# A change to a kernel

A Trainium2 kernel in Tile for eight cores. Each change is traced through the code before it is run; then its result is given, and at the end why.

## The inputs

From the reference program:

~~~python
kernel_name = 'mk_macaron_d1_jaxref_r8_a9ba8a'
_drawn_inputs = setup_float32
def setup_float32(seed: int=0):
    np.random.seed(seed)
    _w = jnp.asarray
    def _L0_attn_setup():
        import jax, jax.numpy as jnp
        import numpy as np
        NUM_HEADS = 16
        key = jax.random.key(0)
        x = jax.random.normal(key, (4, 256, 128), dtype=jnp.float32)
        return {'x': x}
    _L0_attn_in = _L0_attn_setup()
    def _L0_ffn_setup():
        import jax, jax.numpy as jnp
        import numpy as np
        D_MODEL = 128
        NUM_EXPERTS = 8
        TOP_K = 2
        B, S = (4, 256)
        key = jax.random.key(0)
        ks = jax.random.split(key, 7)
        scale_in = 1.0 / np.sqrt(D_MODEL)
        scale_hid = 1.0 / np.sqrt(2 * D_MODEL)
        return {'x': jax.random.normal(ks[0], (B, S, D_MODEL), dtype=jnp.float32), 'Wg': jax.random.normal(ks[1], (D_MODEL, NUM_EXPERTS), dtype=jnp.float32) * scale_in, 'bg': jnp.zeros((NUM_EXPERTS,), dtype=jnp.float32), 'W1': jax.random.normal(ks[2], (NUM_EXPERTS, D_MODEL, 2 * D_MODEL), dtype=jnp.float32) * scale_in, 'b1': jnp.zeros((NUM_EXPERTS, 2 * D_MODEL), dtype=jnp.float32), 'W2': jax.random.normal(ks[3], (NUM_EXPERTS, 2 * D_MODEL, D_MODEL), dtype=jnp.float32) * scale_hid, 'b2': jnp.zeros((NUM_EXPERTS, D_MODEL), dtype=jnp.float32)}
    _L0_ffn_in = _L0_ffn_setup()
    _d = {'L0_attn_x': _L0_attn_in['x'], 'L0_ffn_Wg': _L0_ffn_in['Wg'], 'L0_ffn_bg': _L0_ffn_in['bg'], 'L0_ffn_W1': _L0_ffn_in['W1'], 'L0_ffn_b1': _L0_ffn_in['b1'], 'L0_ffn_W2': _L0_ffn_in['W2'], 'L0_ffn_b2': _L0_ffn_in['b2']}
    _x0 = _d['L0_attn_x']
    _d['L0_attn_x'] = jax.random.normal(jax.random.fold_in(jax.random.key(0), 1), (16, 512, 128), dtype=_x0.dtype)
    del _x0
    return _d
def setup_float32(seed=0):
    import zlib
    import numpy as np
    out = dict(_drawn_inputs(seed))
    spreads = {'L0_ffn_bg': (0.0, 0.1), 'L0_ffn_b1': (0.0, 0.1), 'L0_ffn_b2': (0.0, 0.1)}
    factors = {}
    for name, (base, spread) in spreads.items():
        noise = np.random.default_rng([zlib.crc32(name.encode()), seed]).standard_normal(out[name].shape)
        drawn = base * np.exp(spread * noise) if base else spread * noise
        out[name] = jnp.asarray(drawn.astype(out[name].dtype))
    for name, factor in factors.items():
        out[name] = (out[name] * factor).astype(out[name].dtype)
    return out
def setup_inputs():
    return {k: jnp.asarray(v).astype(jnp.bfloat16) for k, v in setup_float32(0).items()}
~~~

## The kernel

This version passes the check below.

~~~python
import numpy as np
import ml_dtypes
import concourse.bass as bass
from concourse import mybir
BF = mybir.dt.bfloat16
F32 = mybir.dt.float32
AF = mybir.ActivationFunctionType
OP = mybir.AluOpType
AX = mybir.AxisListType
P = 128
NE = 8
NH = 16
SHIFT = 40.0
GUARD = 72.0
WARM = 30
def input_shard_spec():
    return {"L0_attn_x": (("core_a", "core_b", "hbm"), None, None)}
def _constants():
    ident = np.eye(P, dtype=np.float32)
    center = np.eye(P, dtype=np.float32)
    center[P - 1, :] = -1.0
    center[:, P - 1] = 0.0
    mean = np.full((P, P), -1.0 / 512.0, dtype=np.float32)
    last = np.zeros((P, P), dtype=np.float32)
    last[0, P - 1] = 1.0
    d = np.arange(P) % 32
    cols = np.zeros((P, 2), dtype=np.float32)
    cols[:, 0] = np.where(d < 8, GUARD / 0.5, 0.0)
    cols[:, 1] = d == 9
    return np.concatenate([ident, center, mean, last, cols], axis=1).astype(ml_dtypes.bfloat16)
def kernel(tc, ins, outs):
    nc = tc.nc
    x_in, out = ins["L0_attn_x"], outs[0]
    cst_dram = nc.inline_tensor(_constants(), name="cst")
    NCST = P * 4 + 2
    import contextlib
    with contextlib.ExitStack() as es:
        es.enter_context(tc.block(schedule_with_timeline_sim=True))
        cp = es.enter_context(tc.sbuf_pool(name="const", bufs=1))
        wk = es.enter_context(tc.sbuf_pool(name="work", bufs=2))
        sm = es.enter_context(tc.sbuf_pool(name="small", bufs=4))
        ep = es.enter_context(tc.sbuf_pool(name="e", bufs=1))
        ps_z = es.enter_context(tc.psum_pool(name="ps_z", bufs=2))
        ps_f = es.enter_context(tc.psum_pool(name="ps_f", bufs=1))
        ps_m = es.enter_context(tc.psum_pool(name="ps_m", bufs=1))
        dp = es.enter_context(tc.tile_pool(name="dram", bufs=2, space=bass.MemoryType.DRAM))
        sc_es = contextlib.ExitStack()
        ps_sc = sc_es.enter_context(tc.psum_pool(name="ps_sc", bufs=2))
        x0 = cp.tile([P, 4, P], BF, name="x0")
        nc.sync.dma_start(out=x0[:], in_=x_in[0, :, :].rearrange("(p k) d -> p k d", k=4))
        wgr = cp.tile([P, NE], BF, name="wgr")
        nc.sync.dma_start(out=wgr[:], in_=ins["L0_ffn_Wg"][:, :])
        x1in = cp.tile([P, 4, P], BF, name="x1in")
        nc.sync.dma_start(out=x1in[:], in_=x_in[1, :, :].rearrange("(p k) d -> p k d", k=4))
        bgr = cp.tile([1, NE], BF, name="bgr")
        nc.sync.dma_start(out=bgr[:], in_=ins["L0_ffn_bg"][:].rearrange("(o e) -> o e", o=1))
        cst = cp.tile([P, NCST], BF, name="cst")
        nc.scalar.dma_start(out=cst[:], in_=cst_dram[:, :])
        b1r = cp.tile([1, NE * 256], BF, name="b1r")
        nc.scalar.dma_start(out=b1r[:], in_=ins["L0_ffn_b1"][:, :].rearrange("(o e) h -> o (e h)", o=1))
        w1 = cp.tile([P, NE, 256], BF, name="w1")
        for q in range(2):
            nc.scalar.dma_start(out=w1[:, 4 * q : 4 * q + 4, :], in_=ins["L0_ffn_W1"][4 * q : 4 * q + 4, :, :].rearrange("e d h -> d e h"))
        b2 = cp.tile([P, P], BF, name="b2")
        nc.vector.memset(b2[:], 0.0)
        nc.sync.dma_start(out=b2[0:NE, :], in_=ins["L0_ffn_b2"][:, :])
        w2 = cp.tile([P, NE, 2, P], BF, name="w2")
        nc.sync.dma_start(out=w2[:], in_=ins["L0_ffn_W2"][:, :, :].rearrange("e (p c) d -> p e (c d)", c=2))
        xs_in = [x0, x1in]
        eps = cp.tile([P, 1], F32, name="eps")
        nc.vector.memset(eps[:], 1e-5)
        nshift = cp.tile([P, 1], F32, name="nshift")
        nc.vector.memset(nshift[:], -SHIFT)
        mhalf = cp.tile([P, 4, 1], F32, name="mhalf")
        nc.gpsimd.memset(mhalf[:], -0.5)
        ident = cst[:, 0:P]
        center = cst[:, P : 2 * P]
        ones = cst[:, 2 * P : 3 * P]
        lastrow = cst[0:1, 3 * P : 4 * P]
        gcols = cp.tile([P, 2], F32, name="gcols")
        nc.gpsimd.tensor_copy(gcols[:], cst[:, 4 * P : 4 * P + 2])
        hot = cp.tile([P, 1], BF, name="hot")
        nc.gpsimd.memset(hot[:], 1.0)
        ident32 = cp.tile([P, P], F32, name="ident32")
        nc.scalar.copy(ident32[:], ident)
        nc.scalar.preload_act_table_set("natural_log_exp_and_others")
        xa_s, cx_s = [], []
        for i in range(3):
            v = cp.tile([P, 4, P], F32, name=f"xa{i}")
            nc.gpsimd.memset(v[:, :, P - 1 : P], 1.0)
            xa_s.append(v)
            v = cp.tile([P, 4, P], BF, name=f"cx{i}")
            nc.gpsimd.memset(v[:], 0.0)
            cx_s.append(v)
        turn = [0]
        warm = cp.tile([P, 256], BF, name="warm")
        nc.vector.memset(warm[:], 0.0)
        def warm_up(n):
            w = ps_z.tile([P, 256], F32, tag="z", name="w")
            for _ in range(n):
                nc.tensor.matmul(w[:], lhsT=warm[:, 0:P], rhs=warm[:, 0:256], start=True, stop=True)
        def fill(n):
            w = ps_z.tile([P, 512], F32, tag="z", name="w")
            for _ in range(n):
                nc.tensor.matmul(w[:], lhsT=warm[:, 0:P], rhs=cst[:, 0:512], start=True, stop=True)
        wg = cp.tile([P, 2, NE], BF, name="wg")
        def prep_wg():
            t = ps_f.tile([P, NE], F32, tag="f", name="t")
            nc.tensor.matmul(t[:], lhsT=center, rhs=wgr[:], start=True, stop=False)
            nc.tensor.matmul(t[:], lhsT=lastrow, rhs=bgr[:], start=False, stop=True)
            nc.vector.tensor_copy(wg[:, 0, :], t[:])
            nc.vector.tensor_tensor(wg[:, 1, :], t[:], wg[:, 0, :], OP.subtract)
        w1c = cp.tile([P, NE, 2, P], BF, name="w1c")
        def prep_w1():
            for q in range(2):
                t = ps_sc.tile([P, 2, 512], F32, tag="sc", name="t")
                for i in range(2):
                    qq = 2 * q + i
                    nc.tensor.matmul(t[:, i, :], lhsT=center, rhs=w1[:, 2 * qq : 2 * qq + 2, :], start=True, stop=False)
                    nc.tensor.matmul(t[:, i, :], lhsT=lastrow, rhs=b1r[:, qq * 512 : qq * 512 + 512], start=False, stop=True)
                for i in range(2):
                    src = t[:, i, :].rearrange("q (e p c) -> q e c p", c=2, e=2)
                    dst = w1c[:, 4 * q + 2 * i : 4 * q + 2 * i + 2, :, :]
                    nc.scalar.copy(dst, src)
        xm = []
        va = cp.tile([P, 8, 4, 4, 32], BF, name="va")
        xhT = cp.tile([P, 8, 512], BF, name="xhT")
        mus = cp.tile([P, 8], F32, name="mus")
        over = cp.tile([P, 2], BF, name="over")
        def prep_attn_tiles():
            for g in range(4):
                nc.gpsimd.memset(va[:, 2 * g : 2 * g + 2], 0.0)
                nc.gpsimd.memset(va[:, 2 * g : 2 * g + 2, :, :, 8:9], 1.0)
            v = cp.tile([P, 4, 4, 512], BF, name="xm")
            for g in range(4):
                nc.gpsimd.memset(v[:, g], 0.0)
            xm.append(v)
        x1 = [cp.tile([P, 4, P], F32, name=f"x1_{b}") for b in range(2)]
        x2 = [cp.tile([P, 4, P], F32, name=f"x2_{b}") for b in range(2)]
        xo = [cp.tile([P, 4, P], BF, name=f"xo_{b}") for b in range(2)]
        def ln_stats(src, nk, pool_pow=False):
            st = sm.tile([P, nk, 6], F32, tag="st", name="st")
            mv = sm.tile([P, nk, 2], F32, tag="mv", name="mv")
            for k in range(nk):
                nc.vector.bn_stats(st[:, k, :], src[:, k, :])
            for k in range(nk):
                nc.vector.bn_aggr(mv[:, k, :], st[:, k, :])
            rs = sm.tile([P, nk, 1], F32, tag="rs", name="rs")
            if pool_pow:
                nc.gpsimd.tensor_scalar(out=rs[:], in0=mv[:, :, 1:2], scalar1=1e-5, scalar2=None, op0=OP.add)
                nc.gpsimd.tensor_tensor(rs[:], rs[:], mhalf[:, 0:nk, :], OP.pow)
            else:
                nc.scalar.activation(rs[:], mv[:, :, 1:2], AF.Ln, bias=eps[:])
                nc.scalar.activation(rs[:], rs[:], AF.Exp, scale=-0.5)
            return mv, rs
        def ffn_prep(src, tagp, busy=False, bcast=0):
            pool, tag = tagp
            nk = src.shape[1]
            N = nk * P
            mv, rs = ln_stats(src, nk, busy)
            i = turn[0] % 3
            turn[0] += 1
            xa, cx = xa_s[i], cx_s[i]
            for k in range(nk):
                nc.vector.tensor_scalar(out=xa[:, k, 0 : P - 1], in0=src[:, k, 0 : P - 1], scalar1=mv[:, k, 0:1], scalar2=rs[:, k, :], op0=OP.subtract, op1=OP.mult)
            pt = pool.tile([P, N], F32, tag=tag, name="pt")
            for k in range(nk):
                nc.tensor.transpose(pt[:, k * P : k * P + P], xa[:, k, :], ident32[:])
            xT = wk.tile([P, N], BF, tag="xT", name="xT", bufs=4)
            if busy:
                nc.vector.tensor_copy(xT[:], pt[:])
            else:
                nc.scalar.copy(xT[:], pt[:])
            xl = wk.tile([P, N], BF, tag="xl", name="xl")
            nc.vector.tensor_tensor(xl[:], pt[:], xT[:], OP.subtract)
            p = [xT]
            yield p
            lg = pool.tile([P, nk, NE], F32, tag=tag, name="lg")
            for k in range(nk):
                ks = slice(k * P, k * P + P)
                nc.tensor.matmul(lg[:, k, :], lhsT=xT[:, ks], rhs=wg[:, 0, :], start=True, stop=False)
                nc.tensor.matmul(lg[:, k, :], lhsT=xT[:, ks], rhs=wg[:, 1, :], start=False, stop=False)
                nc.tensor.matmul(lg[:, k, :], lhsT=xl[:, ks], rhs=wg[:, 0, :], start=False, stop=True)
            m8 = sm.tile([P, nk, 8], F32, tag="m8", name="m8")
            for k in range(nk):
                nc.vector.max(m8[:, k, :], lg[:, k, :])
            d = sm.tile([P, nk, NE], F32, tag="d", name="d")
            nc.vector.tensor_tensor(d[:], lg[:], m8[:, :, 0:1].to_broadcast([P, nk, NE]), OP.subtract)
            mk = sm.tile([P, nk, NE], F32, tag="mk", name="mk")
            nc.vector.tensor_tensor(mk[:], lg[:], m8[:, :, 1:2].to_broadcast([P, nk, NE]), OP.is_ge)
            ex = sm.tile([P, nk, NE], F32, tag="ex", name="ex")
            nc.scalar.activation(ex[:], d[:], AF.Exp)
            ew = sm.tile([P, nk, NE], F32, tag="ew", name="ew")
            nc.vector.tensor_tensor(ew[:], ex[:], mk[:], OP.mult)
            s = sm.tile([P, nk, 1], F32, tag="s", name="s")
            nc.vector.reduce_sum(s[:], ew[:], axis=AX.X)
            r = sm.tile([P, nk, 1], F32, tag="r", name="r")
            nc.vector.reciprocal(r[:], s[:])
            c32 = wk.tile([P, nk, NE], F32, tag="c32", name="c32", bufs=4)
            nc.vector.scalar_tensor_tensor(out=c32[:], in0=ew[:], scalar=0.5, in1=r[:].to_broadcast([P, nk, NE]), op0=OP.mult, op1=OP.mult)
            nc.vector.tensor_copy(cx[:, 0:nk, 0:NE], c32[:])
            p.extend([cx, c32])
            yield p
            ct = pool.tile([P, N], BF, tag=tag, name="ct")
            for k in range(nk):
                nc.tensor.transpose(ct[:, k * P : k * P + P], cx[:, k, :], ident)
            combT = wk.tile([P, N], BF, tag="combT", name="combT", bufs=4)
            nc.vector.tensor_copy(combT[:], ct[:])
            cb_all = None
            if bcast:
                cd = dp.tile([bcast, N], BF, tag="cd", name="cd")
                nc.gpsimd.dma_start(out=cd[:], in_=combT[NE - bcast : NE, :])
                cb_all = wk.tile([P, bcast, N], BF, tag="cball", name="cball", bufs=1)
                nc.gpsimd.dma_start(out=cb_all[:], in_=cd[:].rearrange("(o e) n -> o (e n)", o=1).to_broadcast([P, bcast * N]))
            p.extend([combT, cb_all])
            yield p
        class Ffn:
            def __init__(self, src, dst, prep, ytag, how, split=False):
                self.src, self.dst, self.prep, self.ytag, self.how = src, dst, prep, ytag, how
                self.nk = src.shape[1]
                self.split = split
                self.N = self.nk * P
                self.y = self.acc = None
                self.h = {}
                self.xe = {}
            def second(self, out_t, h, e, first, last):
                for k in range(self.nk):
                    for c in range(2):
                        nc.tensor.matmul(out_t[:, k, :], lhsT=h[:, c, k * P : k * P + P], rhs=w2[:, e, c, :], start=(first and c == 0), stop=(last and c == 1), skip_group_check=True)
            def z(self, e, zt, wide, eng, cs=(0, 1)):
                N, nk, how = self.N, self.nk, self.how[e]
                if 0 in cs:
                    self.cb(e)
                    self.h[e] = wk.tile([P, 2, N], BF, tag="h", name="h", bufs=4)
                xe, h = self.xe[e], self.h[e]
                w = 2 if wide else 1
                for c0 in range(0, 2, w):
                    if c0 not in cs:
                        continue
                    z = zt[0].tile([P, w, N], F32, tag=zt[1], name="z", bufs=2)
                    for c in range(w):
                        nc.tensor.matmul(z[:, c, :], lhsT=w1c[:, e, c0 + c, :], rhs=xe[:], start=True, stop=True)
                    hs = h[:, c0 : c0 + w, :]
                    if how == "s":
                        cbs = self.prep[4][:, e - NE + self.prep[4].shape[1], :]
                        nc.vector.scalar_tensor_tensor(out=hs, in0=z[:], scalar=0.0, in1=cbs.unsqueeze(1).to_broadcast([P, w, N]), op0=OP.max, op1=OP.mult)
                    elif eng == "v":
                        nc.vector.tensor_scalar(out=hs, in0=z[:], scalar1=0.0, scalar2=None, op0=OP.max)
                    else:
                        nc.scalar.activation(hs, z[:], AF.Relu)
            def cb(self, e):
                if e in self.xe:
                    return
                N, nk, how = self.N, self.nk, self.how[e]
                xe = self.prep[0]
                if how == "p":
                    cx = self.prep[1]
                    cb = ps_z.tile([P, N], BF, tag="z", name="cb")
                    for k in range(nk):
                        nc.tensor.transpose(cb[:, k * P : k * P + P], cx[:, k, e : e + 1].to_broadcast([P, P]), ident)
                    xt = xe
                    xe = wk.tile([P, N], BF, tag="xse", name="xse", bufs=6)
                    nc.vector.tensor_tensor(xe[:], xt[:], cb[:], OP.mult)
                self.xe[e] = xe
            def s(self, e, yt=None):
                yt = yt or (ps_z, "z")
                nk, how, h = self.nk, self.how[e], self.h.pop(e)
                if how == "a":
                    if self.acc is None:
                        self.acc = wk.tile([P, nk, P], F32, tag="acc", name="acc")
                    ye = yt[0].tile([P, nk, P], F32, tag=yt[1], name="ye")
                    self.second(ye, h, e, True, True)
                    for k in range(nk):
                        nc.vector.scalar_tensor_tensor(
                            out=self.acc[:, k, :], in0=ye[:, k, :], scalar=self.prep[2][:, k, e : e + 1],
                            in1=(self.src if e == 0 else self.acc)[:, k, :], op0=OP.mult, op1=OP.add)
                    return
                if self.y is None:
                    self.y = self.ytag[0].tile([P, nk, P], F32, tag=self.ytag[1], name="y")
                    combT = self.prep[3]
                    for k in range(nk):
                        nc.tensor.matmul(self.y[:, k, :], lhsT=combT[:, k * P : k * P + P], rhs=b2[:], start=(k == 0), stop=False, skip_group_check=True)
                self.second(self.y, h, e, False, e == NE - 1)
                if e == NE - 1 and self.split:
                    for k in range(self.nk):
                        nc.vector.tensor_tensor(self.dst[:, k, :], self.y[:, k, :], (self.src if self.acc is None else self.acc)[:, k, :], OP.add)
                elif e == NE - 1:
                    nc.vector.tensor_tensor(self.dst, self.y[:], self.src if self.acc is None else self.acc[:], OP.add)
        def attn_prep(b, tagp, tagq):
            pool, tag = tagp
            mv, rs = ln_stats(x1[b], 4, True)
            v = va[:, 4 * b : 4 * b + 4]
            for k in range(4):
                nc.vector.tensor_scalar(
                    out=v[:, :, k, :, 0:8], in0=x1[b][:, k, :].rearrange("p (g r d) -> p g r d", g=4, d=8),
                    scalar1=mv[:, k, 0:1], scalar2=rs[:, k, :], op0=OP.subtract, op1=OP.mult)
            sq = sm.tile([P, 4, 4, 4, 8], F32, tag="sq", name="sq", bufs=2)
            for k in range(4):
                nc.gpsimd.tensor_tensor(sq[:, :, k], v[:, :, k, :, 0:8], v[:, :, k, :, 0:8], OP.mult)
            mu = tagq[0].tile([P, 4], F32, tag=tagq[1], name="mu")
            for g in range(4):
                for k in range(4):
                    nc.tensor.matmul(mu[:, g : g + 1], lhsT=v[:, g, k].rearrange("p r c -> p (r c)"), rhs=ones[:, 0:1], start=(k == 0), stop=(k == 3))
            nc.vector.tensor_copy(mus[:, 4 * b : 4 * b + 4], mu[:])
            for gg in range(2):
                yield xhT
                pt = (tagp, tagq)[gg][0].tile([P, 2, 512], BF, tag=(tagp, tagq)[gg][1], name="pt")
                for g in range(2):
                    for k in range(4):
                        nc.tensor.transpose(pt[:, g, k * P : k * P + P], v[:, 2 * gg + g, k].rearrange("p r c -> p (r c)"), ident)
                for g in range(2):
                    gi = 4 * b + 2 * gg + g
                    nc.vector.tensor_scalar(out=xhT[:, gi, :], in0=pt[:, g, :], scalar1=mus[:, gi : gi + 1], scalar2=None, op0=OP.add)
            guard(b, sq)
            guard_mean(b)
            yield xhT
        def attn_prep0():
            mv, rs = ln_stats(x1[0], 4)
            yield 0
            v = va[:, 0:4]
            sq = sm.tile([P, 4, 4, 4, 8], F32, tag="sq", name="sq", bufs=2)
            for k in range(4):
                nc.vector.tensor_scalar(
                    out=v[:, :, k, :, 0:8], in0=x1[0][:, k, :].rearrange("p (g r d) -> p g r d", g=4, d=8),
                    scalar1=mv[:, k, 0:1], scalar2=rs[:, k, :], op0=OP.subtract, op1=OP.mult)
                nc.gpsimd.tensor_tensor(sq[:, :, k], v[:, :, k, :, 0:8], v[:, :, k, :, 0:8], OP.mult)
            n2 = sm.tile([P, 68], F32, tag="n2", name="n2", bufs=2)
            n2v = n2[:, 0:64].rearrange("p (g k r) -> p g k r", g=4, k=4)
            def norms(k0, k1):
                for k in range(k0, k1):
                    nc.vector.reduce_sum(n2v[:, :, k, :], sq[:, :, k], axis=AX.X)
            mu = ps_z.tile([P, 4], F32, tag="z", name="mu")
            for g in range(4):
                for k in range(4):
                    nc.tensor.matmul(mu[:, g : g + 1], lhsT=v[:, g, k].rearrange("p r c -> p (r c)"), rhs=ones[:, 0:1], start=(k == 0), stop=(k == 3))
            norms(0, 2)
            nc.vector.tensor_copy(mus[:, 0:4], mu[:])
            nc.vector.scalar_tensor_tensor(out=n2[:, 64:68], in0=mus[:, 0:4], scalar=gcols[:, 0:1], in1=mus[:, 0:4], op0=OP.mult, op1=OP.mult)
            norms(2, 4)
            top = sm.tile([P, 1], F32, tag="top", name="top", bufs=2)
            pts = []
            for gg in range(2):
                pool, tag = ((ps_m, "m"), (ps_z, "z"))[gg]
                pt = pool.tile([P, 2, 512], BF, tag=tag, name="pt")
                for g in range(2):
                    for k in range(4):
                        nc.tensor.transpose(pt[:, g, k * P : k * P + P], v[:, 2 * gg + g, k].rearrange("p r c -> p (r c)"), ident)
                pts.append(pt)
            for g in range(4):
                nc.vector.tensor_scalar(out=xhT[:, g, :], in0=pts[g // 2][:, g % 2, :], scalar1=mus[:, g : g + 1], scalar2=None, op0=OP.add)
                if g == 0:
                    nc.vector.reduce_max(top[:], n2[:], axis=AX.X)
                    yield 1
                    nc.vector.tensor_scalar(out=over[:, 0:1], in0=top[:], scalar1=GUARD, scalar2=None, op0=OP.is_gt)
                if g == 1:
                    yield 2
            yield 3
        n2s, flag = [], []
        def guard(b, sq):
            n2 = sm.tile([P, 68], F32, tag="n2", name="n2", bufs=2)
            nc.vector.reduce_sum(n2[:, 0:64], sq[:].rearrange("p g k r d -> p (g k r) d"), axis=AX.X)
            n2s.append(n2)
        def guard_mean(b):
            n2 = n2s[0]
            mb = mus[:, 4 * b : 4 * b + 4]
            nc.vector.scalar_tensor_tensor(out=n2[:, 64:68], in0=mb, scalar=gcols[:, 0:1], in1=mb, op0=OP.mult, op1=OP.mult)
            top = sm.tile([P, 1], F32, tag="top", name="top", bufs=2)
            nc.vector.reduce_max(top[:], n2[:], axis=AX.X)
            nc.vector.tensor_scalar(out=over[:, b : b + 1], in0=top[:], scalar1=GUARD, scalar2=None, op0=OP.is_gt)
        bias0 = cp.tile([P, 1], F32, name="bias0")
        def hold(tagp):
            t = tagp[0].tile([P, 1], F32, tag=tagp[1], name="t")
            nc.tensor.matmul(t[:], lhsT=ones, rhs=over[:, 0:1], start=True, stop=True)
            nc.vector.tensor_scalar(out=bias0[:], in0=t[:], scalar1=1e30, scalar2=-SHIFT, op0=OP.mult, op1=OP.add)
        def guard_flag(tagp):
            cnt = tagp[0].tile([1, 1], F32, tag=tagp[1], name="cnt")
            for b in range(2):
                nc.tensor.matmul(cnt[:], lhsT=over[:, b : b + 1], rhs=hot[:], start=(b == 0), stop=(b == 1))
            fl = cp.tile([1, 1], mybir.dt.int32, name="fl")
            nc.vector.tensor_copy(fl[:], cnt[:])
            flag.append(fl)
        def true_max():
            rv = nc.values_load(flag[0][0:1, 0:1], min_val=0, max_val=2 * P,
                                skip_runtime_bounds_check_because="a count of partitions, only compared with zero")
            with tc.If(rv > 0, preferred_fallthrough_block=False):
                sa = ep.tile([P, 8, 4, 4, 8], F32, tag="sa", name="sa")
                xq = ep.tile([P, 512], BF, tag="xq", name="xq")
                xi = ep.tile([P, 512], BF, tag="xi", name="xi")
                vi = ep.tile([P, 4, 4, 32], BF, tag="vi", name="vi")
                mi = sm.tile([P, 1], F32, tag="mi", name="mi", bufs=1)
                ex = ep.tile([P, 4, 512], BF, tag="sex", name="ex")
                po = ep.tile([P, 512], F32, tag="po", name="po")
                ai = sm.tile([P, 4, 4, 8], F32, tag="ai", name="ai", bufs=1)
                mx = sm.tile([P, 4, 4], F32, tag="mx", name="mx", bufs=1)
                rd = sm.tile([P, 4, 4, 1], F32, tag="srd", name="srd", bufs=1)
                with tc.For_i(0, 8, 1) as i:
                    nc.vector.tensor_copy(vi[:], va[:, bass.ds(i, 1)].squeeze(1))
                    nc.vector.tensor_copy(xi[:], xhT[:, bass.ds(i, 1), :].squeeze(1))
                    nc.vector.tensor_copy(mi[:], mus[:, bass.ds(i, 1)])
                    for r in range(4):
                        rows = slice(32 * r, 32 * r + 32)
                        for I in range(0, 4, 2):
                            sc = ps_sc.tile([P, 2, 512], F32, tag="sc", name="sc")
                            for j in range(2):
                                nc.tensor.matmul(sc[:, j, :], lhsT=xi[rows, (I + j) * P : (I + j) * P + P], rhs=xi[rows, :], start=True, stop=True)
                            nc.vector.reduce_max(mx[:, I : I + 2, r], sc[:], axis=AX.X)
                    nc.vector.tensor_scalar(out=vi[:, :, :, 9], in0=mx[:], scalar1=-1.0, scalar2=None, op0=OP.mult)
                    nc.vector.tensor_scalar(out=xi[:], in0=xi[:], scalar1=gcols[:, 1:2], scalar2=None, op0=OP.add)
                    pt = ps_m.tile([P, 512], BF, tag="m", name="pt")
                    for k in range(4):
                        nc.tensor.transpose(pt[:, k * P : k * P + P], vi[:, k].rearrange("p r c -> p (r c)"), ident)
                    nc.vector.tensor_scalar(out=xq[:], in0=pt[:], scalar1=mi[:], scalar2=None, op0=OP.add)
                    pv = ps_z.tile([P, 512], F32, tag="z", name="pv")
                    for r in range(4):
                        rows = slice(32 * r, 32 * r + 32)
                        for J in range(0, 4, 2):
                            sc = ps_sc.tile([P, 2, 512], F32, tag="sc", name="sc")
                            for j in range(2):
                                nc.tensor.matmul(sc[:, j, :], lhsT=xi[rows, (J + j) * P : (J + j) * P + P], rhs=xq[rows, :], start=True, stop=True)
                            nc.scalar.activation(ex[:, J : J + 2, :], sc[:], AF.Exp)
                        for j in range(4):
                            nc.tensor.matmul(pv[rows, :], lhsT=vi[:, j, r, :], rhs=ex[:, j, :], start=(j == 0), stop=(j == 3), skip_group_check=True)
                    nc.vector.tensor_copy(po[:], pv[:])
                    pt = ps_m.tile([P, 4, 4, 32], F32, tag="m", name="pt")
                    for k in range(4):
                        nc.tensor.transpose(pt[:, k].rearrange("p r c -> p (r c)"), po[:, k * P : k * P + P], ident32[:])
                    nc.vector.reciprocal(rd[:], pt[:, :, :, 8:9])
                    nc.vector.tensor_tensor(ai[:], pt[:, :, :, 0:8], rd[:].to_broadcast([P, 4, 4, 8]), OP.mult)
                    nc.vector.tensor_copy(sa[:, bass.ds(i, 1)].squeeze(1), ai[:])
                for b in range(2):
                    for k in range(4):
                        dst = x1[b][:, k, :].rearrange("p (g r d) -> p g r d", g=4, d=8)
                        nc.vector.tensor_tensor(dst, sa[:, 4 * b : 4 * b + 4, k], dst, OP.add)
                nc.vector.tensor_copy(x2[0][:, 3, :], x1[0][:, 3, :])
                nc.vector.memset(va[:, :, :, :, 0:8], 0.0)
                nc.vector.memset(xhT[:], 0.0)
        def mask(b, k0, k1):
            for r in range(4):
                rows = slice(32 * r, 32 * r + 32)
                nc.gpsimd.tensor_copy(xm[0][rows, :, r, k0 * P : k1 * P], xhT[rows, 4 * b : 4 * b + 4, k0 * P : k1 * P])
        def score(sc_ap, b, h, J, n0, n1, full):
            g, r = h // 4, 32 * (h % 4)
            xh = xhT[:, 4 * b : 4 * b + 4]
            if full:
                nc.tensor.matmul(sc_ap, lhsT=xm[0][:, g, h % 4, J * P : J * P + P], rhs=xh[:, g, n0 * P : n1 * P], start=True, stop=True)
            else:
                nc.tensor.matmul(sc_ap, lhsT=xh[r : r + 32, g, J * P : J * P + P], rhs=xh[r : r + 32, g, n0 * P : n1 * P], start=True, stop=True)
        def attn(b, res, rt):
            a3 = ep.tile([P, 4, 4, 4, P], BF, tag="a3", name="a3", bufs=2)
            a20 = [ep.tile([P, 4, 4, P], BF, tag=f"a20_{g}", name="a20") for g in range(4)]
            a1 = ep.tile([P, 4, 2, 4, P], BF, tag="a1", name="a1")
            t3 = ep.tile([P, 4, 3, 4, P], BF, tag="t3", name="t3")
            t2 = ep.tile([P, 4, 2, 4, P], BF, tag="t2", name="t2")
            t1 = ep.tile([P, 4, 1, 4, P], BF, tag="t1", name="t1")
            bias = bias0 if b == 0 else nshift
            def blk(J, I, h):
                g, r = h // 4, h % 4
                u, v = 2 * (g // 2) + r // 2, 2 * (r % 2) + g % 2
                if J == 3:
                    return a3[:, g, I, r, :]
                if J == 2 and I <= 2:
                    return a20[g][:, I, r, :]
                if J == 0 and I == 0:
                    return a20[g][:, 3, r, :]
                if J == 1 and I <= 1:
                    return a1[:, u, I, v, :]
                if I == 3:
                    return t3[:, g, J, r, :]
                if I == 2:
                    return t2[:, g, J, r, :]
                return t1[:, u, 0, v, :]
            res.append(blk)
            for u in range(NH // 2):
                sc = ps_sc.tile([P, 2, 4, P], F32, tag="sc", name="sc")
                for q in range(2):
                    score(sc[:, q, :, :], b, 2 * u + q, 3, 0, 4, u >= rt)
                if b == 0 and u == 0:
                    hold(Z)
                g, r = u // 2, 2 * (u % 2)
                nc.scalar.activation(a3[:, g, :, r : r + 2, :].rearrange("p i h c -> p h i c"), sc[:], AF.Exp, bias=bias[:])
                if u % 2 == 1:
                    nc.sync.dma_start_transpose(out=t3[:, g].rearrange("p i h c -> p (i h) c"), in_=a3[:, g, 0:3].rearrange("p i h c -> p (i h c)"))
                yield u
            for u in range(NH // 2):
                sc = ps_sc.tile([P, 2, 4, P], F32, tag="sc", name="sc")
                for q in range(2):
                    score(sc[:, q, 0:3, :], b, 2 * u + q, 2, 0, 3, True)
                    score(sc[:, q, 3, :], b, 2 * u + q, 0, 0, 1, True)
                g, r = u // 2, 2 * (u % 2)
                nc.scalar.activation(a20[g][:, :, r : r + 2, :].rearrange("p i h c -> p h i c"), sc[:], AF.Exp, bias=bias[:])
                if u % 2 == 1:
                    nc.sync.dma_start_transpose(out=t2[:, g].rearrange("p i h c -> p (i h) c"), in_=a20[g][:, 0:2].rearrange("p i h c -> p (i h c)"))
                yield u
            for u in range(NH // 4):
                sc = ps_sc.tile([P, 4, 2, P], F32, tag="sc", name="sc")
                hb = (u // 2) * 8 + (u % 2) * 2
                for gg in range(2):
                    for q in range(2):
                        score(sc[:, 2 * q + gg, :, :], b, hb + 4 * gg + q, 1, 0, 2, True)
                nc.scalar.activation(a1[:, u].rearrange("p i h c -> p h i c"), sc[:], AF.Exp, bias=bias[:])
                nc.sync.dma_start_transpose(out=t1[:, u].rearrange("p i h c -> p (i h) c"), in_=a1[:, u, 0].rearrange("p h c -> p (h c)"))
                yield u
        def attn_pv(b, blk, I, tagp):
            pv = tagp[0].tile([P, NH, 16], F32, tag=tagp[1], name="pv")
            for q in range(4):
                for h in range(4 * q, 4 * q + 4):
                    for j in range(4):
                        nc.tensor.matmul(pv[:, h, 0:9], lhsT=blk(j, I, h), rhs=va[:, 4 * b + h // 4, j, h % 4, 0:9], start=(j == 0), stop=(j == 3))
                if q < 3:
                    yield q
            rd = sm.tile([P, NH, 1], F32, tag="rd", name="rd")
            if b == 0:
                nc.vector.tensor_scalar(out=rd[:], in0=pv[:, :, 8:9], scalar1=1e-30, scalar2=None, op0=OP.max)
                nc.vector.reciprocal(rd[:], rd[:])
            else:
                nc.vector.reciprocal(rd[:], pv[:, :, 8:9])
            at = sm.tile([P, NH, 8], F32, tag="at", name="at")
            nc.vector.tensor_tensor(at[:], pv[:, :, 0:8], rd[:].to_broadcast([P, NH, 8]), OP.mult)
            nc.vector.tensor_tensor(x2[b][:, I, :], at[:].rearrange("p h d -> p (h d)"), x1[b][:, I, :], OP.add)
            yield 3
        def gather(every, b, k0, k1):
            n = (k1 - k0) * P
            src = xo[b][:, k0:k1, :].rearrange("p k d -> p (k d)")
            dst = every[:, :, b, k0 * P : k1 * P]
            with tc.collective(replica_groups=[list(range(8))], shared_outs=[dst], sems=1) as cc:
                (recv,) = cc.sems
                inc = cc.remote_dma_broadcast_einops(dst, src, remote_sem=recv, repeat="R p f -> S p R f")
                cc.wait_inc(recv, inc, acquire=[dst])
            nc.sync.dma_start(out=out[:, :, :].rearrange("(r b) (p k) d -> p b r k d", b=2, k=4)[:, b, :, k0:k1, :], in_=dst)
        F, M, Z, SC = (ps_f, "f"), (ps_m, "m"), (ps_z, "z"), (ps_sc, "sc")
        hp = tc.high_priority
        def run(g, n=99):
            r = None
            for _ in range(n):
                v = next(g, None)
                if v is None:
                    return r
                r = v
            return r
        def hrun(g, n=99):
            with hp():
                return run(g, n)
        p0, p1 = ffn_prep(xs_in[0][:], M), ffn_prep(xs_in[1][:], F, bcast=3)
        f = Ffn(xs_in[0][:], x1[0][:], run(p0, 1), M, "aapppppp", split=True)
        prep_wg()
        prep_w1()
        warm_up(WARM)
        blks = []
        with tc.manual_schedule(engines={mybir.EngineType.PE}):
            hrun(p0, 1)
            f.z(0, SC, False, "a")
            f.z(1, SC, True, "a")
            f1 = Ffn(xs_in[1][:], x1[1][:], run(p1, 1), F, "pppppsss")
            with hp():
                f.cb(2)
                f.cb(3)
            f.s(0, M)
            f.s(1, SC)
            f.z(2, SC, True, "a")
            hrun(p0, 1)
            run(p1, 1)
            f.cb(4)
            for e in range(3, NE):
                f.z(e, SC, True, "a")
                f.s(e - 1)
                if e + 2 < NE:
                    f.cb(e + 2)
                if e == 5:
                    run(p1, 1)
                if e == 6:
                    f1.cb(0)
            f1.cb(1)
            f1.cb(2)
            f.s(7)
            prep_attn_tiles()
        with tc.manual_schedule(engines={mybir.EngineType.PE, mybir.EngineType.Activation, mybir.EngineType.DVE}):
            f1.z(0, SC, True, "a")
            f1.z(1, SC, True, "a")
            pa = attn_prep0()
            run(pa, 1)
            f1.cb(3)
            f1.s(0)
            f1.z(2, SC, True, "a")
            f1.cb(4)
            f1.s(1)
            f1.z(3, SC, True, "a")
            run(pa, 1)
            f1.z(4, SC, True, "a")
            at = attn(0, blks, 4)
            run(pa, 1)
            run(at, 1)
            run(pa)
            f1.s(2)
            mask(0, 3, 4)
            mask(0, 0, 3)
        with tc.manual_schedule(engines={mybir.EngineType.PE}):
            pa = attn_prep(1, F, F)
            for u in range(20):
                if u > 0:
                    run(at, 1)
                for e, c in {1: [(5, 0)], 2: [(5, 1), (6, 0)], 3: [(6, 1)], 4: [(7, 0), (7, 1)]}.get(u, []):
                    f1.z(e, Z, False, "v", (c,))
                if 1 <= u < 6:
                    f1.s(2 + u)
                if u in (8, 9):
                    fill(1)
                if 10 <= u < 13:
                    hrun(pa, 1)
                if u == 11:
                    pv3 = attn_pv(0, blks[0], 3, M)
                if 11 <= u < 15:
                    hrun(pv3, 1)
                if u == 15:
                    pv2 = attn_pv(0, blks[0], 2, F)
                if u in (15, 16, 18):
                    hrun(pv2, 1)
                if u == 17:
                    guard_flag(M)
            fill(2)
        true_max()
        with tc.manual_schedule(engines={mybir.EngineType.PE}):
            mask(1, 3, 4)
            mask(1, 0, 3)
            at = attn(1, blks, 2)
            pv0, pv1, pv3 = attn_pv(0, blks[0], 0, F), attn_pv(0, blks[0], 1, F), None
            for u in range(20):
                run(at, 1)
                if u == 0:
                    fill(4)
                if u == 1:
                    hrun(pv2, 1)
                if 2 <= u < 6:
                    hrun(pv0, 1)
                if u in (7, 9, 11, 12):
                    hrun(pv1, 1)
                if u == 7:
                    pc = ffn_prep(x2[0][:, 2:4, :], M, busy=True)
                    fc = Ffn(x2[0][:, 2:4, :], xo[0][:, 2:4, :], hrun(pc, 1), M, "aapppppp")
                if u == 8:
                    fc.z(0, Z, True, "v")
                if u == 9:
                    hrun(pc, 1)
                    fc.z(1, Z, True, "v")
                if u == 11:
                    fc.s(0, M)
                if u == 12:
                    fc.cb(2)
                if u == 13:
                    fc.s(1, M)
                    fc.z(2, Z, True, "v")
                if u == 14:
                    hrun(pc, 1)
                    fc.cb(3)
                    pv3 = attn_pv(1, blks[1], 3, F)
                if u in (14, 16, 18):
                    hrun(pv3, 1)
                if u in (15, 17, 19):
                    e = (u - 11) // 2
                    fc.s(e)
                    fc.z(e + 1, Z, True, "v")
                    fc.cb(e + 2)
                if u == 18:
                    pd = ffn_prep(x2[0][:, 0:2, :], Z, busy=True)
                    fd = Ffn(x2[0][:, 0:2, :], xo[0][:, 0:2, :], hrun(pd, 1), None, "aapppppp")
            sc_es.close()
            ps_t = es.enter_context(tc.psum_pool(name="ps_t", bufs=1))
            A, B, ZZ = (ps_t, "pa"), (ps_t, "pb"), (ps_t, "zz")
            fd.ytag = A
            pa = ffn_prep(x2[1][:, 2:4, :], B)
            pb = ffn_prep(x2[1][:, 0:2, :], A)
            pvs = [pv3, None] + [g for I in (2, 0, 1) for g in [attn_pv(1, blks[1], I, F)] * 4 + [None] * 2]
            seq = [(fc, 5), (fc, 6), (fc, 7)] + [(fd, e) for e in range(NE)]
            i = 0
            while i < len(seq):
                for _ in range(2):
                    g = pvs.pop(0) if pvs else None
                    if g:
                        hrun(g, 1)
                if i == 0 or i == 4:
                    hrun(pd, 1)
                if i == 6:
                    fa = Ffn(x2[1][:, 2:4, :], xo[1][:, 2:4, :], hrun(pa, 1), B, "aapppppp")
                    seq += [(fa, e) for e in range(NE)]
                if i == 7 or i == 11:
                    hrun(pa, 1)
                if i == 13:
                    fb = Ffn(x2[1][:, 0:2, :], xo[1][:, 0:2, :], hrun(pb, 1), A, "aapppppp")
                    seq += [(fb, e) for e in range(NE)]
                if i == 14 or i == 18:
                    hrun(pb, 1)
                g, e = seq[i]
                if i + 2 < len(seq):
                    seq[i + 2][0].cb(seq[i + 2][1])
                if i + 1 < len(seq):
                    seq[i + 1][0].z(seq[i + 1][1], ZZ, True, "a")
                g.s(e)
                i += 1
        every = ep.tile([P, 8, 2, 512], BF, tag="a3", name="every", bufs=2)
        gather(every, 0, 0, 4)
        gather(every, 1, 2, 4)
        gather(every, 1, 0, 2)
~~~

## The check

Each version is built for the chip and then run in the instruction-level simulator with its race detector on. The run must end, and the outputs must be finite and agree with the reference within bounds. A version can fail by a data race, a semaphore race, a deadlock, NaN or inf, wrong values, a read of memory that it has not written, or a refusal by the build. The simulator fills memory that was never written with NaN and refuses most reads of bytes that still belong to an earlier tile. Tile gives a tile its slot at its first write; tiles of one tag take their slots in the order in which the code first writes them, while other ready work may be reordered; a deadlock over slots is found when the kernel is built.

## Change 1, to the kernel above

~~~diff
--- before.py
+++ after.py
@@ -598,24 +598,24 @@
             for u in range(20):
                 if u > 0:
                     run(at, 1)
-                for e, c in {1: [(5, 0)], 2: [(5, 1), (6, 0)], 3: [(6, 1)], 4: [(7, 0), (7, 1)]}.get(u, []):
-                    f1.z(e, Z, False, "v", (c,))
-                if 1 <= u < 6:
-                    f1.s(2 + u)
-                if u in (8, 9):
+                if u in (2, 4, 6):
+                    f1.z(4 + u // 2, Z, False, "v")
+                if u in (1, 3, 5, 7, 8):
+                    f1.s({1: 3, 3: 4, 5: 5, 7: 6, 8: 7}[u])
+                if u == 9:
                     fill(1)
-                if 10 <= u < 13:
+                if 14 <= u < 17:
                     hrun(pa, 1)
-                if u == 11:
+                if u == 10:
                     pv3 = attn_pv(0, blks[0], 3, M)
-                if 11 <= u < 15:
+                if 10 <= u < 14:
                     hrun(pv3, 1)
-                if u == 15:
-                    pv2 = attn_pv(0, blks[0], 2, F)
-                if u in (15, 16, 18):
+                if u == 17:
+                    pv2 = attn_pv(0, blks[0], 2, M)
+                if u >= 17:
                     hrun(pv2, 1)
-                if u == 17:
-                    guard_flag(M)
+                if u == 18:
+                    guard_flag(Z)
             fill(2)
         true_max()
         with tc.manual_schedule(engines={mybir.EngineType.PE}):
~~~

### Trace

1. The diff, hunk by hunk, all inside the `for u in range(20):` loop that precedes `true_max()`.
   - The table of half `f1.z` calls becomes `f1.z(4 + u // 2, Z, False, "v")` at u = 2, 4, 6. It touches tag "z" of `ps_z` and tag "h".
   - `f1.s(3..7)` moves from u = 1..5 to u = 1, 3, 5, 7, 8. It touches y in tag "f", x1[1] and h.
   - `fill(1)` runs at u = 9 only, in tag "z".
   - `pa` (`attn_prep(1, F, F)`) moves from u = 10..12 to 14..16. It touches tag "f", xhT, va, mus and over.
   - `pv3` stays in tag "m" and moves one trip earlier, to 10..13.
   - `pv2` starts at u = 17, changes from F to M, and is stepped at u = 17, 18, 19.
   - `guard_flag` goes to u = 18 and from M to Z.

2. The f1 calls by hand. Before the loop, z(0)..z(4) and s(0)..s(2) have been issued, so `f1.h` holds 3 and 4.
   - u=1: s(3). u=2: z(5). u=3: s(4). u=4: z(6). u=5: s(5). u=6: z(7). u=7: s(6). u=8: s(7).
   - Each `self.h.pop(e)` finds its entry.
   - `4 + u // 2` gives 5, 6, 7. With the default `cs=(0, 1)` both halves are written before the matching s.
   - Live h tiles never exceed two here, against `bufs=4`. For experts 5..7, how is "s", and `cbs` reads `self.prep[4]` at index e - 8 + 3 = 0, 1, 2. That list entry was appended by `run(p1, 1)` at e == 5 of the first block.

   The rewritten schedule feeds f1 correctly.

3. Does z in Z fit? `w = 1` and N = 512, so each z is [P,1,512] F32, one 2 KiB bank, and `ps_z` has two. Each is consumed by the vector `scalar_tensor_tensor` right after its matmul, with one PSUM input and SBUF `cbs`, legal for that engine. `fill` and the guard count come later in the same tag, and each is closed by its own readers or by its matmuls.

4. Is tag "f" free for `pa`? f1's y took it at s(0), through `yt = F`. Its last reader is `nc.vector.tensor_tensor(self.dst, self.y[:], ...)` inside s(7), at u = 8. `pa` first writes `mu` at u = 14. x1[1], which `ln_stats(x1[b], 4, True)` reads, is the output of that same add. The three steps at 14, 15, 16 cover: mu up to the first `yield xhT`; pt of gg = 0 up to the second; pt of gg = 1, then `guard`, `guard_mean` and the final yield. In tag "f", mu is read by `tensor_copy(mus...)` before the first pt, and each pt by its two `tensor_scalar` adds. Nothing stays open there.

5. Is over[:,1] written before `guard_flag`? `guard_mean(1)` writes `over[:, b : b + 1]` in the third step, u = 16. The matmuls reading `over` come at u = 18. cnt is [1,1] F32 in tag "z", read by `nc.vector.tensor_copy(fl[:], cnt[:])`. This closes, and `flag[0]` exists for `true_max`.

6. `pv3` at u = 10..13 takes four steps, so it runs to `yield 3`.
   - It needs a3 and t3, produced by attn's steps 0..7. Step u of `at` has run by loop trip u, since step 0 ran before the loop.
   - Tag "m" was last used by `pts[0]` of `attn_prep0`, whose readers are in `run(pa)` before this block.
   - After the fourth step, pv has been read by the `rd` and `at` instructions and can be released.

   So at u = 14 "m" is empty.

7. `pv2` now: `attn_pv(0, blks[0], 2, M)`. The generator creates pv at its first step, and yields after q = 0, 1 and 2. Condition `u >= 17` gives exactly three steps: u = 17 (heads 0..3), 18 (heads 4..7), 19 (heads 8..11). Data: I = 2 needs a3, a20 and t2, all issued by attn steps up to 15, so operands are in place. The fourth step, heads 12..15 and the reads of pv, has not run when the loop ends.

8. Where is that fourth step? In the next block: `if u == 1:` then `hrun(pv2, 1)`, after `true_max()`. The old code also left pv2 one step short, with steps at 15, 16, 18, but its pv sat in "f". The question is whether anything between needs "m".

9. Inside `true_max`, which is traced whatever the flag's value: `pt = ps_m.tile([P, 512], BF, tag="m", name="pt")`, first written by `nc.tensor.transpose(pt[:, k * P : k * P + P], ...)`, and later a second `ps_m.tile([P, 4, 4, 32], F32, tag="m", name="pt")`. Tag "f" is not used anywhere in that block; its PSUM tags are "sc", "z" and "m". `ps_m` was made with `bufs=1`. pv2's pv holds that sole slot from u = 17.

10. Can the last step of pv2 move ahead of the If to free the slot?
    - It reads `va[:, 4 * b + h // 4, j, h % 4, 0:9]` with h // 4 = 3. The If body ends with `nc.vector.memset(va[:, :, :, :, 0:8], 0.0)`, written earlier in the code, so those matmuls depend on the If.
    - Its final add also reads `x1[b][:, I, :]`, which the If updates through `dst`.
    - Its matmuls lie in a later `manual_schedule` block for PE, behind attn(1) scores that read xhT, memset in the If.
    - An If is scheduled as one unit, so nothing from after it interleaves with its body.

    So pt waits for the release of pv, the release waits for the fourth step, and the fourth step waits for the If that contains pt. That is a closed cycle.

11. Does the branch being untaken at run time break it? No: slots are assigned when the code is scheduled, and both pt tiles are part of that schedule. The fault is therefore met at build, regardless of the inputs.

12. The remaining places. `guard_flag(Z)` at u = 18 and `fill(2)` after the loop use "z", freed before the If takes pv there; cnt's copy precedes `values_load`. In the second block `pv0` takes "f", free after `pa`. `pc` at u = 7 takes "m", after the u = 1 step that would have ended pv2. These add no further suspicion.

13. Weighing. The f1 rearrangement, the later `pa`, the earlier `pv3` and the moved flag all close. The move of `pv2` from F to M leaves its tile open across `true_max`, which needs the only "m" slot twice. The cycle exists on every schedule and precedes any numerical result. The forecast is a deadlock over slots, reported when the kernel is built.

Verdict before the run: it deadlocks (chance of passing: 3 in 100).

### Result

The version deadlocked.

~~~text
concourse.bass_interp.DeadlockException: Deadlock detected!
Tile pt_1180 (needed by I-1120, BassTileConditionalBlock from kernel.py::385) is waiting for a slot of tag 'm' of pool 'ps_m' (bufs=1); all of that tag's slots are held by pv_1041.
If the tiles on a line above must be live at the same time, raise bufs= for their tag or give some of them another tag.
Core 0, ins I-1257, InstTensorCopy from kernel.py::440 deadlocked waiting for instruction I-1254, InstMemset from kernel.py::436 to complete in instruction I-1257
Core 0, ins I-1258, InstTensorCopy from kernel.py::440 deadlocked waiting for instruction I-1254, InstMemset from kernel.py::436 to complete in instruction I-1258
Core 0, ins I-1275, InstMatmult from kernel.py::447 deadlocked waiting for instruction I-1254, InstMemset from kernel.py::436 to complete in instruction I-1275
Core 0, ins I-1275, InstMatmult from kernel.py::447 deadlocked waiting for instruction
~~~

## Trying a fix

Steps 8 to 10 found it: pt_1180, needed by I-1120, wants the one slot of 'm' in 'ps_m', held by pv_1041, which is pv2's pv. The message is cut. pv2 needs a slot the If never takes, keeping its last step behind it: tag "f".

~~~diff
--- before.py
+++ after.py
@@ -612,5 +612,5 @@
                     hrun(pv3, 1)
                 if u == 17:
-                    pv2 = attn_pv(0, blks[0], 2, M)
+                    pv2 = attn_pv(0, blks[0], 2, F)
                 if u >= 17:
                     hrun(pv2, 1)
~~~

Tag "f" is empty once pa's last pt is read at u = 16, so pv2 can take it at u = 17 and hold it across the If, which uses only "sc", "z" and "m". Its fourth step at u = 1 precedes pv0's first write at u = 2. PSUM size is unchanged. The remaining risk is a second fault hidden in the rearranged f1, pa or flag steps, whose slots and values all close by hand. Chance of passing: 92 in 100.

The patched version passed the check.

The run confirms that `pv2` in F breaks the slot cycle, and the check found no fault behind it in the rest of the patched version, which was not run on a chip. The patch cures the fault for the check and adds no wait around the If. It gives up one part of the change, the move of `pv2` to M. The f1, `pa`, `pv3` and flag hunks passed together; none was tested alone.

## Why change 1 failed

The deciding rule comes from the code and the message: a tile in a single-slot tag must not stay open across a block that needs that tag, when its last step depends on the block. An If is scheduled as one unit, so the slot cannot be freed halfway. Before the change `pv2` was left one step short in the same way, but in tag "f", which the If never takes.

On a chip. The build stops while the instructions are being ordered, so no program exists and nothing reaches a chip.

The trace in hindsight. The forecast was right. Steps 7 to 10 decided it, and the message names the same pair of tiles.

A false detail, in step 4: "f1's y took it at s(0), through `yt = F`". `f1.s(0)` passes no `yt`; the tile comes from the constructor's `ytag`, `self.ytag[0].tile(...)`, which is F. The conclusion about "f" stands. Step 10 is inexact too: the If body does not end with the `va` memset, since `nc.vector.memset(xhT[:], 0.0)` follows it; the dependence on the If is the same. In step 6 the two adds that read `pts[0]` are issued by the second and third `run(pa, 1)`, not by the closing `run(pa)`; they still precede the block.

Step 11's claim that an untaken branch does not help is supported by the message, since the stuck unit is the conditional block itself.

To carry over. When a generator's PSUM tile moves to another tag, count its steps up to the next conditional block; if the last step falls after it, check that the block can still get every slot of that tag that it needs, if any, while the tile is open. If it cannot, the last step must be free to be scheduled ahead of the block, with no dependence on it. Either condition is enough: `pv2` in F meets the first, since the If needs no slot of tag "f", although its last step depends on the If.
